# A change to a kernel

A Trainium2 kernel in raw Bass. Each change is traced through the code before it is run; then its result is given, and at the end why.

## The inputs

From the reference program:

~~~python
kernel_name = 'mk_adaln_d1_jaxref_r8_e9f245'
_drawn_inputs = setup_inputs
def setup_inputs(seed: int=0):
    np.random.seed(seed)
    _w = jnp.asarray
    def _L0_attn_setup():
        import jax, jax.numpy as jnp
        import numpy as np
        B, T, D, H = (2, 256, 128, 16)
        DH = D // H
        key = jax.random.key(seed)
        k1, k2, k3 = jax.random.split(key, 3)
        x = jax.random.normal(k1, (B, T, D), dtype=jnp.float32)
        Wqkv = jax.random.normal(k2, (D, 3 * D), dtype=jnp.float32) * (1.0 / np.sqrt(D))
        Wproj = jax.random.normal(k3, (D, D), dtype=jnp.float32) * (1.0 / np.sqrt(D))
        return {'x': x, 'Wqkv': Wqkv, 'Wproj': Wproj}
    _L0_attn_in = _L0_attn_setup()
    def _L0_ffn_setup():
        import jax, jax.numpy as jnp
        import numpy as np
        B, T, D, DFF, E = (4, 256, 128, 512, 8)
        key = jax.random.key(seed)
        ks = jax.random.split(key, 4)
        s_in = 1.0 / np.sqrt(D)
        s_ff = 1.0 / np.sqrt(DFF)
        return {'x': jax.random.normal(ks[0], (B, T, D), dtype=jnp.float32), 'gate_W': jax.random.normal(ks[1], (D, E), dtype=jnp.float32) * s_in, 'gate_b': jnp.zeros((E,), dtype=jnp.float32), 'W1': jax.random.normal(ks[2], (E, D, DFF), dtype=jnp.float32) * s_in, 'b1': jnp.zeros((E, DFF), dtype=jnp.float32), 'W2': jax.random.normal(ks[3], (E, DFF, D), dtype=jnp.float32) * s_ff, 'b2': jnp.zeros((E, D), dtype=jnp.float32)}
    _L0_ffn_in = _L0_ffn_setup()
    _L0_c = _w((lambda *s: np.random.randn(*s).astype(np.float32) * 0.05)(16, 128))
    _L0_wmod = _w((lambda *s: np.random.randn(*s).astype(np.float32) * 0.05)(128, 6 * 128) * 128 ** (-0.5))
    _d = {'L0_attn_x': _L0_attn_in['x'], 'L0_attn_Wqkv': _L0_attn_in['Wqkv'], 'L0_attn_Wproj': _L0_attn_in['Wproj'], 'L0_ffn_gate_W': _L0_ffn_in['gate_W'], 'L0_ffn_gate_b': _L0_ffn_in['gate_b'], 'L0_ffn_W1': _L0_ffn_in['W1'], 'L0_ffn_b1': _L0_ffn_in['b1'], 'L0_ffn_W2': _L0_ffn_in['W2'], 'L0_ffn_b2': _L0_ffn_in['b2'], 'L0_c': _L0_c, 'L0_wmod': _L0_wmod}
    _x0 = _d['L0_attn_x']
    _d['L0_attn_x'] = jax.random.normal(jax.random.fold_in(jax.random.key(seed), 1), (16, 512, 128), dtype=_x0.dtype)
    del _x0
    return _d
def setup_inputs(seed=0):
    import zlib
    import numpy as np
    out = dict(_drawn_inputs(seed))
    spreads = {'L0_ffn_gate_b': (0.0, 0.1), 'L0_ffn_b1': (0.0, 0.483), 'L0_ffn_b2': (0.0, 0.333)}
    factors = {}
    for name, (base, spread) in spreads.items():
        noise = np.random.default_rng([zlib.crc32(name.encode()), seed]).standard_normal(out[name].shape)
        drawn = base * np.exp(spread * noise) if base else spread * noise
        out[name] = jnp.asarray(drawn.astype(out[name].dtype))
    for name, factor in factors.items():
        out[name] = (out[name] * factor).astype(out[name].dtype)
    return out
~~~

## The kernel

This version passes the check below. Parts that the changes do not touch are left out, as marked.

~~~python
from contextlib import ExitStack
import concourse.bass as bass
from concourse import mybir
ALU = mybir.AluOpType
ACT = mybir.ActivationFunctionType
F32 = mybir.dt.float32
BF16 = mybir.dt.bfloat16
I32 = mybir.dt.int32
U32 = mybir.dt.uint32
AX_X = mybir.AxisListType.X
P = 128
PARTS = 3
NEG = -1e30
BANK = 512
EPS = 1e-5
SLOTS = 40
GROUP_SLOTS = 10
AT = {
    "xT": 8, "q": 10, "k": 13, "aT": 16, "v": 18, "proj": 19,
    "h2T": 31, "logit": 33, "logit_T": 35, "rank": 39, "max_T": (28, 7), "pv": (4, 6, 8, 9),
    "hT": 9, "q_f": 11, "q_hi": 12, "k_f": 14, "k_hi": 15, "aT_copy": 17, "v_copy": 19, "neg_copy": (29, 8),
    "h2T_copy": 32, "logit_copy": 34,
# ... lines 23 to 28 left out
def block_kernel(nc, x, Wqkv, Wproj, gate_W, gate_b, W1, b1, W2, b2, c, wmod, out):
    NB, T, D = x.shape
    E = gate_W.shape[1]
    DFF = W1.shape[2]
    H = 16
    DH = D // H
    NT = T // P
    NG = H // 4
    N = NB * T
    SCALE = float(DH) ** -0.5
    ROWS = PARTS * PARTS * DH
    ROWS_MAX = ROWS + PARTS
    CAP = N + P
    SPARE = E * CAP
    RW = 388
    IDX = 3 * D
    TILES = N // P + E
    FC = DFF // P
    RING = 8
    NO_TOKEN = float(2 * N)
    assert T == BANK and D == P and NT == 4 and NG == 4 and NB % 2 == 0 and NB >= 8 and TILES % RING == 0
    parts_d = nc.dram_tensor("parts_d", [2, PARTS, DH, H, T], BF16).ap()
    mod_d = nc.dram_tensor("mod_d", [NB, 4, D], F32).ap()
    rows_d = nc.dram_tensor("rows_d", [E * CAP + P, RW], F32).ap()
    b1_d = nc.dram_tensor("b1_d", [PARTS, E * DFF], BF16).ap()
    b2_d = nc.dram_tensor("b2_d", [PARTS, E * D], BF16).ap()
    ctx = ExitStack()
    with ctx:
        def sb(name, shape, dt=F32):
            return ctx.enter_context(nc.sbuf_tensor(name, shape, dt))
        def psum(name, shape, dt=F32):
            return ctx.enter_context(nc.psum_tensor(name, shape, dt))
        def sem(name):
            return ctx.enter_context(nc.semaphore(name))
        sn_ps = psum("sn_ps", [P, 3, BANK])
        st_ps = psum("st_ps", [P, 2, BANK])
        pv_ps = psum("pv_ps", [P, BANK])
        m0_ps = psum("m0_ps", [P, BANK])
        m1_ps = psum("m1_ps", [P, BANK])
        ident = sb("ident", [P, P])
        ident_b = sb("ident_b", [P, P], BF16)
        causal = sb("causal", [P, P], BF16)
        before = sb("before", [P, P], BF16)
# ... lines 72 to 74 left out
        gate_w = sb("gate_w", [P, 32])
        gate_bias = sb("gate_bias", [P, E])
        rank_of_e = sb("rank_of_e", [P, E])
        w1 = sb("w1", [P, E * DFF])
        ones3 = sb("ones3", [PARTS, P], BF16)
        eps = sb("eps", [P, NT])
        half = sb("half", [P, NT])
# ... lines 82 to 88 left out
        mod_out = sb("mod_out", [NB, 4, D])
        mod_t0 = sb("mod_t0", [NB, D])
        mod_t1 = sb("mod_t1", [NB, D])
        NBIAS = (E * DFF + E * D) // P
        bias_in = sb("bias_in", [P, NBIAS])
        bias_r = sb("bias_r", [P, NBIAS])
        bias_parts = sb("bias_parts", [P, PARTS, NBIAS], BF16)
# ... lines 96 to 106 left out
        kst = [sb(f"kst{i}", [P, H, T], BF16) for i in range(2)]
# ... lines 108 to 110 left out
        HH = H // 2
# ... lines 112 to 139 left out
        base = sb("base", [P, E])
# ... lines 141 to 156 left out
        t_e_i = sb("t_e_i", [1, TILES], I32)
        base_i = sb("base_i", [1, E], I32)
        pad = sb("pad", [P, RW])
        stack_f = qst[0][:, :, :].rearrange("p h t -> p (h t)").bitcast(F32)
        stack_g = qst[1][:, :, :].rearrange("p h t -> p (h t)").bitcast(F32)
        rows = [stack_f[:, i * RW:(i + 1) * RW] for i in range(RING)]
        h2T_b = [stack_f[:, 3200 + i * P:3200 + (i + 1) * P] for i in range(2)]
        ygb = [stack_f[:, 3584 + i * D:3584 + (i + 1) * D] for i in range(2)]
        hg = [stack_g[:, i * DFF:(i + 1) * DFF] for i in range(2)]
        hgT = [stack_g[:, 1024 + i * DFF:1024 + (i + 1) * DFF] for i in range(2)]
        y_b = [stack_g[:, 2048 + i * D:2048 + (i + 1) * D] for i in range(RING)]
        idx_u = sb("idx_u", [P, RING], U32)
        h_ps, gT_ps = sn_ps, st_ps
        y_ps = [sn_ps[:, 2, :], pv_ps[:, :]]
        hT_ps = [m0_ps, m1_ps]
        w2 = kst[0][:, :, :].rearrange("p h t -> p (h t)").bitcast(F32)[:, 0:E * FC * D]
        bias_rows = kst[1][:, :, :].rearrange("p h t -> p (h t)")
        b1p = bias_rows[0:PARTS, 0:E * DFF]
        b2p = bias_rows[0:PARTS, E * DFF:E * (DFF + D)]
        names = """passed const_done ident_done gate_w_zero w_loaded c_loaded c_exp_done silu_done cT_ready cT_done
            modps_ready modn_done modT_ready modT_done modout_done mod_stored bias_loaded bias_step
            bias_stored bias_rows_loaded stacks_ones vaug_ones pv_zero setup_dve
            pad_done wffn_loaded""".split()
        names += """x_loaded ln1_stat ln1_mv rstd1_add rstd1_done xhat_done xT_ready hT_done qk_ready qk_copied
            r1_done qm_done ql_done v_ready v_copied""".split()
# ... lines 182 to 185 left out
            xhat2_done h2m_done h2_done h2T_ready h2T_copied lgT_ready lgT_copied lg_ready lg_read lmax_done
            first_done fmax_done onehot_done rank_ready posm_done posm_sel pos_done base_done pos_u_done idx_moved
            """.split()
        names += """base_i_done tab_step tab_done pads_stored tB_ready tB_copied hB_ready gelu_done gT_ready gT_copied yB_ready
            ygb_done y_done idx_done""".split()
        S = {n: sem(n) for n in names}
        parts_stored = [sem(f"parts_stored{i}") for i in range(2)]
# ... lines 193 to 197 left out
        def after(eng, name, per, b, k):
            s = S[name] if isinstance(name, str) else name
            v = per * b + k
            if isinstance(v, int) and v <= 0:
                return
            eng.wait_ge(s, v)
        def stand(eng):
            eng.sem_inc(S["passed"], 1)
        def after_scatter(eng, b, par):
            after(eng, scattered[par], 32, b - par, 64)
        STACK_DMAS = 4
        block = ctx.enter_context(nc.Block())
        def steps(eng, step):
            for s in range(6):
                step(s, s % 2, s < NB, 1 <= s <= NB, s >= 2, s >= 3)
            with eng.Fori(3, NB // 2) as i:
                step(2 * i, 0, True, True, True, True)
                step(2 * i + 1, 1, True, True, True, True)
            for s in range(NB, NB + 3):
                step(s, s % 2, False, s <= NB, s <= NB + 1, True)
        @block.sync
        def _(sp):
# ... lines 220 to 224 left out
            sp.dma_start(wqkv[:, :], Wqkv).then_inc(S["w_loaded"], 16)
            sp.dma_start(wproj[:, :], Wproj).then_inc(S["w_loaded"], 16)
            sp.dma_start(gate_bias[:, :], gate_b.partition_broadcast(P)).then_inc(S["w_loaded"], 16)
            nb1 = E * DFF // P
            sp.dma_start(bias_in[:, 0:nb1], b1.rearrange("e (a n) -> (e a) n", n=nb1)).then_inc(S["bias_loaded"], 16)
            sp.dma_start(bias_in[:, nb1:NBIAS], b2.rearrange("e (a n) -> (e a) n", n=E * D // P))\
                .then_inc(S["bias_loaded"], 16)
            sp.wait_ge(S["const_done"], 16)
            for i in range(2):
                sp.dma_start(kst[i][ROWS:ROWS_MAX, :, :].rearrange("r h (a n) -> r (h a) n", n=P),
                             ones3[:, :].unsqueeze(1).to_broadcast([PARTS, H * NT, P])).then_inc(S["stacks_ones"], 16)
            sp.wait_ge(S["bias_step"], 5)
            sp.dma_start(b1_d.rearrange("i (p n) -> p i n", p=P), bias_parts[:, :, 0:nb1])\
                .then_inc(S["bias_stored"], 16)
            sp.dma_start(b2_d.rearrange("i (p n) -> p i n", p=P), bias_parts[:, :, nb1:NBIAS])\
                .then_inc(S["bias_stored"], 16)
            sp.wait_ge(S["modout_done"], 1)
            sp.dma_start(mod_d, mod_out[:, :, :]).then_inc(S["mod_stored"], 16)
            sp.wait_ge(S["mod_stored"], 16)
# ... lines 244 to 290 left out
            def load_max(b, par, half):
                after(sp, "neg_copied", 2, b, half + 1)
                sp.dma_start(qst[par][ROWS:ROWS_MAX, HH * half:HH * (half + 1), :], neg_T[:, :])\
                    .then_inc(max_loaded[half], 16)
            def xt_d(b):
                return x[b].rearrange("(t p) d -> p t d", p=P)
            def mod_row(b):
                return mod_d[b]
            sp.dma_start(w1[:, :].rearrange("p (e f) -> p e f", e=E), W1.rearrange("e p f -> p e f"))\
                .then_inc(S["wffn_loaded"], 16)
            steps(sp, step)
            sp.wait_ge(S["st_ready"], SLOTS * (NB - 1))
            sp.dma_start(w2.rearrange("p (e c d) -> p e c d", e=E, c=FC),
                         W2.rearrange("e (c p) d -> p e c d", p=P)).then_inc(S["wffn_loaded"], 16)
            sp.wait_ge(S["st_ready"], SLOTS * NB)
            sp.wait_ge(S["bias_stored"], 32)
            sp.dma_start(b1p, b1_d).then_inc(S["bias_rows_loaded"], 16)
            sp.dma_start(b2p, b2_d).then_inc(S["bias_rows_loaded"], 16)
            sp.wait_ge(S["base_i_done"], 1)
            sp.wait_ge(S["pad_done"], 1)
            for e in range(E):
                row = sp.value_load(base_i[0:1, e:e + 1], min_val=0, max_val=SPARE - P)
                sp.dma_start(rows_d[bass.ds(row, P), :], pad[:, :]).then_inc(S["pads_stored"], 16)
            sp.dma_start(rows_d[SPARE:SPARE + P, :], pad[:, :]).then_inc(S["pads_stored"], 16)
            sp.wait_ge(S["tab_done"], 1)
            for i in range(2):
                after_scatter(sp, NB - 2 + i, i)
            sp.wait_ge(S["pads_stored"], 16 * (E + 1))
            def load(k, r):
                if not isinstance(k, int):
                    after(sp, "y_done", 1, k, 1 - RING)
                    after(sp, "idx_done", 1, k, 1 - RING)
                row = sp.value_load(t_row_i[0:1, bass.ds(k, 1)], min_val=0, max_val=SPARE)
                sp.dma_start(rows[r], rows_d[bass.ds(row, P), :]).then_inc(row_loaded[r], 16)
            for r in range(RING):
                load(r, r)
# ... lines 327 to 374 left out
            def rstd(mv, var, r, add, done, b):
                g.tensor_tensor(var[:, :], mv[:, :, 1], eps[:, :], op=ALU.add).then_inc(S[add], 1)
                after(pool, add, 1, b, 1)
                g.tensor_tensor(r[:, :], var[:, :], half[:, :], op=ALU.pow).then_inc(S[done], 1)
            def split(b, i):
                after(pool, "qk_copied", 4, b, 2 * i + 2)
                g.tensor_tensor(qk_r[:, i, :], qk_f[:, i, :], qk_parts[:, i, 0, :], op=ALU.subtract)\
                    .then_inc(S["r1_done"], 1)
            def split_last(b, i):
                after(pool, "qm_done", 2, b, i + 1)
                g.tensor_tensor(qk_parts[:, i, 2, :], qk_r[:, i, :], qk_parts[:, i, 1, :], op=ALU.subtract)\
                    .then_inc(S["ql_done"], 1)
            def mask(b, pair):
                after(pool, "exp_done", SLOTS, b, 5 * (pair + 1))
                stand(pool)
                v = probs[pair // 2 % 2][:, 5 * (pair % 2):5 * (pair % 2) + 5, :]
                for blocks, n in ((v[:, 0:4:2, 0:P], (2, 1)),
                                  (v[:, 1:5:2, 0:2 * P].rearrange("p a (b n) -> p a b n", b=2), (2, 2)),
                                  (v[:, 4, :].rearrange("p (a n) -> p a n", a=2)[:, :, 0:P], (2, 1))):
                    pat = [[0, n[0]], [0, n[1]], [1, P]] if n[1] > 1 else [[0, n[0]], [1, P]]
                    last = g.affine_select(out=blocks, in_=blocks, compare_op=ALU.is_ge, fill=0.0, base=0,
                                           pattern=pat, channel_multiplier=-1)
                last.then_inc(S["masked"], 1)
            def scatter(b, par, t):
                if t == 0:
                    after(pool, "pos_u_done", 1, b, 1)
                    after(pool, "x1_done", 1, b, 1)
                    after(pool, "h2_done", 1, b, 1)
                    after(pool, "idx_moved", 1, b, 1)
                    stand(pool)
                g.indirect_dma_start(
                    out=rows_d, out_offset=bass.IndirectOffsetOnAxis(ap=pos_u[:, par, t:t + 1], axis=0),
                    in_=pack[par][:, t, :], in_offset=None, bounds_check=E * CAP - 1, oob_is_err=False)\
                    .then_inc(scattered[par], 16)
# ... lines 409 to 456 left out
            def store(k, r, n):
                after(pool, row_loaded[r], 16, n, 16)
                after(pool, out_stored[r], 16, n - 1, 16)
                stand(pool)
                g.tensor_copy(idx_u[:, r:r + 1], rows[r][:, IDX:IDX + 1]).then_inc(S["idx_done"], 1)
                pool.wait_ge(S["idx_done"], k + 1)
                pool.wait_ge(S["y_done"], k + 1)
                stand(pool)
                g.indirect_dma_start(
                    out=out.rearrange("b t d -> (b t) d"),
                    out_offset=bass.IndirectOffsetOnAxis(ap=idx_u[:, r:r + 1], axis=0),
                    in_=y_b[r], in_offset=None, bounds_check=N - 1, oob_is_err=False).then_inc(out_stored[r], 16)
# ... lines 469 to 476 left out
        def _(act):
# ... lines 478 to 481 left out
            def copy_out(dst, src, name):
                a.activation(dst, src, ACT.Copy).then_inc(S[name], 1)
            def exp(b, q):
                gr = q // GROUP_SLOTS
                if q % GROUP_SLOTS == 0:
                    after(act, "pv_ready", NG, b, gr - 1)
                after(act, "st_ready", SLOTS, b, q + 1)
                a.activation(probs[gr % 2][:, q % GROUP_SLOTS, :], st_ps[:, q % 2, :], ACT.Exp, scale=SCALE)\
                    .then_inc(S["exp_done"], 1)
            def pv_copy(b, gr):
                after(act, "pv_ready", NG, b, gr + 1)
                after(act, "pvT_ready", NG, b, gr - 1)
                copy_out(pvs[:, gr % 2, :], pv_ps[:, :], "pv_copied")
# ... lines 495 to 543 left out
            def gelu(k, r):
                act.wait_ge(S["hB_ready"], k + 1)
                if not (isinstance(k, int) and k < 2):
                    after(act, "gT_ready", 1, k, -1)
                a.activation(hg[r], h_ps[:, r, :], ACT.Gelu).then_inc(S["gelu_done"], 1)
            gelu(0, 0)
            gelu(1, 1)
            with act.Fori(1, TILES // 2) as n:
# ... lines 552 to 554 left out
        def _(pe):
            t_ = nc.tensor
            def mm(o, l, r, start=True, stop=True):
                return t_.matmul(o, l, r, start=start, stop=stop, skip_group_check=True)
            pe.wait_ge(S["const_done"], 16)
            pe.wait_ge(S["silu_done"], 1)
            t_.transpose(m0_ps[:, 0:NB], c_silu[:, :], ident[0:NB, 0:NB]).then_inc(S["cT_ready"], 1)
            pe.wait_ge(S["cT_done"], 1)
            mm(m0_ps[0:NB, :], c_T[:, :], wmod_sb[:, 0:BANK])
            mm(m1_ps[0:NB, 0:6 * D - BANK], c_T[:, :], wmod_sb[:, BANK:6 * D]).then_inc(S["modps_ready"], 1)
            for i in range(6):
                last = mm(pv_ps[:, i * NB:(i + 1) * NB], wmod_sb[:, i * D:(i + 1) * D], c_T[:, :])
            last.then_inc(S["modT_ready"], 1)
            pe.wait_ge(S["modn_done"], 2)
            pe.wait_ge(S["modT_done"], 2)
            pe.wait_ge(S["w_loaded"], 64)
            pe.wait_ge(S["stacks_ones"], 32)
            pe.wait_ge(S["vaug_ones"], 2)
            pe.wait_ge(S["pv_zero"], 1)
            def sn_unit(b, par, u):
                gr, pair, k = u // GROUP_SLOTS, u // 5, u % 5
# ... lines 576 to 581 left out
                for hd, t, col in parts:
# ... lines 583 to 585 left out
                    last = mm(o[:, col + t * P:col + (t + 1) * P], ident_b[:, :], causal[:, :], start=False)
                last.then_inc(S["sn_ready"], 1)
            def st_unit(b, par, u):
                pair, k = u // 5, u % 5
# ... lines 590 to 600 left out
            def pv(b, par, gr, j):
                if j == 0:
                    after(pe, "masked", H // 2, b, 2 * gr + 2)
                    after(pe, "pv_copied", NG, b, gr)
                    after(pe, "v_copied", 1, b, 1)
                for hd in range(4):
                    base_u, X = 5 * (hd // 2), hd % 2
                    u, col = {0: (2 * X, 0), 1: (2 * X + 1, P), 2: (4, 2 * P * X), 3: (2 * X + 1, 0)}[j]
                    last = mm(pv_ps[32 * hd:32 * hd + DH + 1, j * P:T], vaug[par][:, j, 4 * gr + hd, :],
                              probs[gr % 2][:, base_u + u, col:col + T - j * P], start=j == 0, stop=j == NT - 1)
                if j == NT - 1:
                    last.then_inc(S["pv_ready"], 1)
            def pv_transpose(b, gr):
                after(pe, "pv_copied", NG, b, gr + 1)
                for t in range(NT):
                    last = t_.transpose(m1_ps[:, t * P:(t + 1) * P], pvs[:, gr % 2, t * P:(t + 1) * P], ident[:, :])
                last.then_inc(S["pvT_ready"], 1)
            def four_transposes(ps, src, name):
                for t in range(NT):
                    last = t_.transpose(ps[:, t * P:(t + 1) * P], src[:, t, :], ident[:, :])
                last.then_inc(S[name], 1)
            def step(s, p, qkv, mx, soft, close):
                for q in range(SLOTS):
# ... lines 624 to 675 left out
                    if close:
# ... lines 677 to 702 left out
                        if q == AT["rank"]:
                            after(pe, "onehot_done", 1, b, 1)
                            after(pe, "lg_read", 1, b, 1)
                            for t in range(NT + 1):
# ... lines 707 to 709 left out
                                if t < NT:
                                    last = mm(o, before[:, :], onehot[:, t, :], start=t == 0)
                            last.then_inc(S["rank_ready"], 1)
                    if mx:
                        sn_unit(s - 1, 1 - p, q)
# ... lines 715 to 722 left out
                            pv(s - 2, p, gr, j)
            steps(pe, step)
            pe.wait_ge(S["wffn_loaded"], 32)
            pe.wait_ge(S["bias_rows_loaded"], 32)
            pe.wait_ge(S["tab_done"], 1)
            def load_expert(k):
                return pe.value_load(t_e_i[0:1, bass.ds(k, 1)], min_val=0, max_val=E - 1)
            def turn(k, rb, n):
                r = rb % 2
                after(pe, row_loaded[rb], 16, n, 16)
                if not (isinstance(k, int) and k < 2):
                    after(pe, "tB_copied", 1, k, -1)
                t_.transpose(hT_ps[r][:, 0:P], rows[rb][:, 0:D], ident[:, :]).then_inc(S["tB_ready"], 1)
            def up(k, r):
                e = load_expert(k)
                if not (isinstance(k, int) and k < 2):
                    after(pe, "gelu_done", 1, k, -1)
                mm(h_ps[:, r, :], ones3[:, :], b1p[:, bass.ds(e * DFF, DFF)], stop=False)
                after(pe, "tB_copied", 1, k, 1)
                mm(h_ps[:, r, :], h2T_b[r], w1[:, bass.ds(e * DFF, DFF)], start=False).then_inc(S["hB_ready"], 1)
            def turn_hidden(k, r):
                after(pe, "gelu_done", 1, k, 1)
                if not (isinstance(k, int) and k < 2):
                    after(pe, "gT_copied", 1, k, -1)
                for f in range(FC):
                    last = t_.transpose(gT_ps[:, r, f * P:(f + 1) * P], hg[r][:, f * P:(f + 1) * P], ident[:, :])
                last.then_inc(S["gT_ready"], 1)
            def down(k, r):
                e = load_expert(k)
                if not (isinstance(k, int) and k < 2):
                    after(pe, "ygb_done", 1, k, -1)
                mm(y_ps[r][:, 0:D], ones3[:, :], b2p[:, bass.ds(e * D, D)], stop=False)
                after(pe, "gT_copied", 1, k, 1)
                for f in range(FC):
                    last = mm(y_ps[r][:, 0:D], hgT[r][:, f * P:(f + 1) * P],
                              w2[:, bass.ds(e * (FC * D) + f * D, D)], start=False, stop=f == FC - 1)
                last.then_inc(S["yB_ready"], 1)
            for k in range(RING):
                turn(k, k, 0)
                if k >= 2:
                    up(k - 2, k % 2)
                if k >= 3:
                    turn_hidden(k - 3, (k - 3) % 2)
                if k >= 4:
                    down(k - 4, k % 2)
            with pe.Fori(1, TILES // RING) as n:
                for r in range(RING):
                    turn(RING * n + r, r, n)
                    up(RING * n + r - 2, r % 2)
                    turn_hidden(RING * n + r - 3, (r + 1) % 2)
                    down(RING * n + r - 4, r % 2)
            for k in range(TILES, TILES + 4):
                if k < TILES + 2:
                    up(k - 2, k % 2)
                if k < TILES + 3:
                    turn_hidden(k - 3, (k - 3) % 2)
                down(k - 4, k % 2)
        @block.vector
        def _(dve):
            v = nc.vector
            dve.wait_ge(S["c_exp_done"], 1)
            dve.wait_ge(S["c_loaded"], 32)
            v.tensor_scalar(c_exp[:, :], c_exp[:, :], 1.0, None, op0=ALU.add).then_inc(S["setup_dve"], 1)
            dve.wait_ge(S["setup_dve"], 1)
            v.reciprocal(c_exp[:, :], c_exp[:, :]).then_inc(S["setup_dve"], 1)
            dve.wait_ge(S["setup_dve"], 2)
            v.tensor_tensor(c_silu[:, :], c_in[:, :], c_exp[:, :], op=ALU.mult).then_inc(S["silu_done"], 1)
            dve.wait_ge(S["cT_ready"], 1)
            v.tensor_copy(c_T[:, :], m0_ps[:, 0:NB]).then_inc(S["cT_done"], 1)
            dve.wait_ge(S["modps_ready"], 1)
            flat = mod_n[:, :, :].rearrange("b s d -> b (s d)")
            v.tensor_copy(flat[:, 0:BANK], m0_ps[0:NB, :]).then_inc(S["modn_done"], 1)
            v.tensor_copy(flat[:, BANK:6 * D], m1_ps[0:NB, 0:6 * D - BANK]).then_inc(S["modn_done"], 1)
            dve.wait_ge(S["modT_ready"], 1)
            v.tensor_copy(modT[:, :, :].rearrange("p s b -> p (s b)"), pv_ps[:, 0:6 * NB])\
# ... lines 798 to 803 left out
            for src, dst in ((2, 0), (5, 3)):
                v.tensor_scalar(mod_t0[:, :], mod_n[:, src, :], 0.0, 2.0, op0=ALU.is_ge, op1=ALU.mult)\
                    .then_inc(S["setup_dve"], 1)
                v.scalar_tensor_tensor(out=mod_t1[:, :], in0=mod_n[:, src, :], scalar=-1.0, in1=mod_n[:, src, :],
                                       op0=ALU.mult, op1=ALU.max).then_inc(S["setup_dve"], 1)
                n0 += 2
                dve.wait_ge(S["setup_dve"], n0)
                v.tensor_scalar(mod_t1[:, :], mod_t1[:, :], 0.25, None, op0=ALU.max).then_inc(S["setup_dve"], 1)
                n0 += 1
                dve.wait_ge(S["setup_dve"], n0)
                v.scalar_tensor_tensor(out=mod_out[:, dst, :], in0=mod_t0[:, :], scalar=-1.0, in1=mod_t1[:, :],
                                       op0=ALU.add, op1=ALU.mult).then_inc(S["setup_dve"], 1)
                n0 += 1
                dve.wait_ge(S["setup_dve"], n0)
            v.tensor_scalar(mod_out[:, 1, :], mod_n[:, 4, :], 1.0, None, op0=ALU.add).then_inc(S["setup_dve"], 1)
            v.tensor_copy(mod_out[:, 2, :], mod_n[:, 3, :]).then_inc(S["setup_dve"], 1)
            dve.wait_ge(S["setup_dve"], n0 + 2)
            v.tensor_copy(mod_t0[:, :], mod_out[:, 2, :]).then_inc(S["modout_done"], 1)
            dve.wait_ge(S["bias_loaded"], 32)
            v.tensor_copy(bias_parts[:, 0, :], bias_in[:, :]).then_inc(S["bias_step"], 1)
            dve.wait_ge(S["bias_step"], 1)
            v.tensor_tensor(bias_r[:, :], bias_in[:, :], bias_parts[:, 0, :], op=ALU.subtract)\
                .then_inc(S["bias_step"], 1)
            dve.wait_ge(S["bias_step"], 2)
            v.tensor_copy(bias_parts[:, 1, :], bias_r[:, :]).then_inc(S["bias_step"], 1)
            dve.wait_ge(S["bias_step"], 3)
            v.tensor_tensor(bias_parts[:, 2, :], bias_r[:, :], bias_parts[:, 1, :], op=ALU.subtract)\
# ... lines 831 to 833 left out
            def layer_stats(src, tiles, stats, stat):
                for t in tiles:
                    v.bn_stats(stats[:, t, :], src(t)).then_inc(S[stat], 1)
            def layer_mv(stats, mv, stat, mvd, b):
                after(dve, stat, NT, b, NT)
                stand(dve)
                for t in range(NT):
                    v.bn_aggr(mv[:, t, :], stats[:, t, :]).then_inc(S[mvd], 1)
            def normalise(dst, src, tiles, mv, r, name):
                for t in tiles:
                    v.tensor_scalar(dst[:, t, :], src(t), mv[:, t, 0:1], r[:, t:t + 1],
                                    op0=ALU.subtract, op1=ALU.mult).then_inc(S[name], 1)
            def divide(b, gr):
                after(dve, "pvT_ready", NG, b, gr + 1)
                m = m1_ps[:, :].rearrange("p (t h d) -> p t h d", t=NT, h=4)
                v.reciprocal(rsum[:, :, :], m[:, :, :, DH]).then_inc(S["rsum_done"], 1)
                after(dve, "rsum_done", NG, b, gr + 1)
                if gr == 0:
                    after(dve, "aT_ready", 1, b - 1, 1)
                v.tensor_tensor(attn[:, :, 4 * gr:4 * gr + 4, :], m[:, :, :, 0:DH],
                                rsum[:, :, :].unsqueeze(3).to_broadcast([P, NT, 4, DH]), op=ALU.mult)\
                    .then_inc(S["pvn_done"], 1)
            def row_maxima(b, half):
                after(dve, "sn_read", 2 * SLOTS, b, SLOTS * (half + 1))
                by_head = rmax[:, :, HH * half:HH * (half + 1)].rearrange("p t (a x) -> p t a x", x=2)
                bm = bmax[:, 4 * half:4 * half + 4, :, :]
                v.tensor_reduce(by_head[:, 3, :, :], bm[:, :, 0:4:2, :], axis=AX_X, op=ALU.max)\
                    .then_inc(S["rmax_done"], 1)
                v.tensor_reduce(by_head[:, 2, :, :], bm[:, :, 1:5:2, 1:4], axis=AX_X, op=ALU.max)\
                    .then_inc(S["rmax_done"], 1)
                v.tensor_reduce(by_head[:, 1, :, :], bm[:, :, 4, :].rearrange("p a (x k) -> p a x k", x=2),
                                axis=AX_X, op=ALU.max).then_inc(S["rmax_done"], 1)
                v.tensor_copy(by_head[:, 0, :, :], bm[:, :, 1:5:2, 0]).then_inc(S["rmax_done"], 1)
# ... lines 867 to 982 left out
            def link(ins):
                n[0] += 1
                ins.then_inc(S["tab_step"], 1)
                dve.wait_ge(S["tab_step"], n[0])
            v.tensor_copy(base_i[:, :], base[0:1, :]).then_inc(S["base_i_done"], 1)
# ... lines 988 to 1005 left out
            link(v.tensor_scalar(t_e_i[:, :], t_e[:, :], float(E - 1), None, op0=ALU.min))
            v.tensor_copy(t_b[:, :], t_e[:, :]).then_inc(S["tab_done"], 1)
            def tile_in(k, r):
                dve.wait_ge(S["tB_ready"], k + 1)
                if not (isinstance(k, int) and k < 2):
                    after(dve, "hB_ready", 1, k, -1)
                v.tensor_copy(h2T_b[r], hT_ps[r][:, 0:P]).then_inc(S["tB_copied"], 1)
            def tile_hidden(k, r):
                dve.wait_ge(S["gT_ready"], k + 1)
                if not (isinstance(k, int) and k < 2):
                    after(dve, "yB_ready", 1, k, -1)
                v.tensor_copy(hgT[r], gT_ps[:, r, :]).then_inc(S["gT_copied"], 1)
            def tile_close(k, rb, n):
                r = rb % 2
                dve.wait_ge(S["yB_ready"], k + 1)
                after(dve, row_loaded[rb], 16, n, 16)
                v.tensor_tensor(ygb[r], y_ps[r][:, 0:D], rows[rb][:, 2 * D:3 * D], op=ALU.mult)\
                    .then_inc(S["ygb_done"], 1)
                dve.wait_ge(S["ygb_done"], k + 1)
                if not (isinstance(n, int) and n == 0):
                    after(dve, out_stored[rb], 16, n - 1, 16)
                v.tensor_tensor(y_b[rb], ygb[r], rows[rb][:, D:2 * D], op=ALU.add).then_inc(S["y_done"], 1)
            for k in range(RING):
                tile_in(k, k % 2)
                if k >= 3:
                    tile_hidden(k - 3, (k - 3) % 2)
                if k >= 4:
                    tile_close(k - 4, k - 4, 0)
            with dve.Fori(1, TILES // RING) as n:
                for r in range(RING):
                    tile_in(RING * n + r, r % 2)
                    tile_hidden(RING * n + r - 3, (r + 1) % 2)
                    tile_close(RING * n + r - 4, (r - 4) % RING, n if r >= 4 else n - 1)
            for k in range(TILES, TILES + 4):
                if k < TILES + 3:
                    tile_hidden(k - 3, (k - 3) % 2)
                tile_close(k - 4, (k - 4) % RING, TILES // RING - 1)
_INS = ["L0_attn_x", "L0_attn_Wqkv", "L0_attn_Wproj", "L0_ffn_gate_W", "L0_ffn_gate_b", "L0_ffn_W1", "L0_ffn_b1",
        "L0_ffn_W2", "L0_ffn_b2", "L0_c", "L0_wmod"]
def kernel(**inputs):
    import numpy as _np
    import concourse.bacc as _bacc
    from concourse import mybir as _mybir
    from concourse.bass_utils import run_bass_kernel_spmd as _run
    nc = _bacc.Bacc("TRN2", target_bir_lowering=False, num_devices=1)
    arrays, args = {}, []
    for name in _INS:
        a = _np.ascontiguousarray(inputs[name])
        arrays[f"in_{name}_dram"] = a
        args.append(nc.dram_tensor(f"in_{name}_dram", a.shape, _mybir.dt.from_np(a.dtype), kind="ExternalInput").ap())
    shape = inputs["L0_attn_x"].shape
    args.append(nc.dram_tensor("out_0_dram", shape, F32, kind="ExternalOutput").ap())
    block_kernel(nc, *args)
    r = _run(nc, [arrays], core_ids=[0])
    return r.results[0]["out_0_dram"]
~~~

## The check

Each version is built for the chip and then run in the instruction-level simulator with its race detector on. The run must end, and the outputs must be finite and agree with the reference within bounds. A version can fail by a data race, a semaphore race, a deadlock, NaN or inf, wrong values, a read of memory that it has not written, or a refusal by the build. The simulator fills memory that was never written with NaN and refuses most reads of bytes that still belong to an earlier tile. The race detector takes semaphore waits and drains, with what follows from them, as order. Queue order serves between TensorE's matmuls and transposes, except in the row-tile case below; on another engine it does not order a compute instruction's write after an earlier compute instruction's read, whatever the distance. It also counts as data races, when nothing orders them, two engines on one PSUM bank and 32-partition quadrant, reads included; two matmuls from different row tiles of one tiling mode into one bank and quadrant; and two Pool instructions in which different Q7 cores both read or both write the same 16 partitions, the cores being counted from each operand's start partition. A wait on an engine's compute instruction covers its earlier compute instructions. Most reads of SBUF or PSUM bytes last written under another tensor's name are refused, padding included.

## Change 1, to the kernel above

~~~diff
--- before.py
+++ after.py
@@ -44,13 +44,13 @@
     IDX = 3 * D
     TILES = N // P + E
     FC = DFF // P
+    UP = DFF + FC
     RING = 8
     NO_TOKEN = float(2 * N)
     assert T == BANK and D == P and NT == 4 and NG == 4 and NB % 2 == 0 and NB >= 8 and TILES % RING == 0
     parts_d = nc.dram_tensor("parts_d", [2, PARTS, DH, H, T], BF16).ap()
     mod_d = nc.dram_tensor("mod_d", [NB, 4, D], F32).ap()
     rows_d = nc.dram_tensor("rows_d", [E * CAP + P, RW], F32).ap()
-    b1_d = nc.dram_tensor("b1_d", [PARTS, E * DFF], BF16).ap()
     b2_d = nc.dram_tensor("b2_d", [PARTS, E * D], BF16).ap()
     ctx = ExitStack()
     with ctx:
@@ -75,7 +75,7 @@
         gate_w = sb("gate_w", [P, 32])
         gate_bias = sb("gate_bias", [P, E])
         rank_of_e = sb("rank_of_e", [P, E])
-        w1 = sb("w1", [P, E * DFF])
+        w1 = sb("w1", [P, E * UP])
         ones3 = sb("ones3", [PARTS, P], BF16)
         eps = sb("eps", [P, NT])
         half = sb("half", [P, NT])
@@ -89,7 +89,8 @@
         mod_out = sb("mod_out", [NB, 4, D])
         mod_t0 = sb("mod_t0", [NB, D])
         mod_t1 = sb("mod_t1", [NB, D])
-        NBIAS = (E * DFF + E * D) // P
+        NBIAS = E * D // P
+        b1_in = sb("b1_in", [E * FC, P])
         bias_in = sb("bias_in", [P, NBIAS])
         bias_r = sb("bias_r", [P, NBIAS])
         bias_parts = sb("bias_parts", [P, PARTS, NBIAS], BF16)
@@ -162,20 +163,17 @@
         rows = [stack_f[:, i * RW:(i + 1) * RW] for i in range(RING)]
         h2T_b = [stack_f[:, 3200 + i * P:3200 + (i + 1) * P] for i in range(2)]
         ygb = [stack_f[:, 3584 + i * D:3584 + (i + 1) * D] for i in range(2)]
-        hg = [stack_g[:, i * DFF:(i + 1) * DFF] for i in range(2)]
-        hgT = [stack_g[:, 1024 + i * DFF:1024 + (i + 1) * DFF] for i in range(2)]
-        y_b = [stack_g[:, 2048 + i * D:2048 + (i + 1) * D] for i in range(RING)]
+        hgT = [stack_g[:, i * DFF:(i + 1) * DFF] for i in range(2)]
+        w1_b = [stack_g[:, 1024 + i * UP:1024 + (i + 1) * UP] for i in range(2)]
+        y_b = [stack_g[:, 2176 + i * D:2176 + (i + 1) * D] for i in range(RING)]
         idx_u = sb("idx_u", [P, RING], U32)
-        h_ps, gT_ps = sn_ps, st_ps
-        y_ps = [sn_ps[:, 2, :], pv_ps[:, :]]
+        h_ps, y_ps = sn_ps, st_ps
         hT_ps = [m0_ps, m1_ps]
         w2 = kst[0][:, :, :].rearrange("p h t -> p (h t)").bitcast(F32)[:, 0:E * FC * D]
-        bias_rows = kst[1][:, :, :].rearrange("p h t -> p (h t)")
-        b1p = bias_rows[0:PARTS, 0:E * DFF]
-        b2p = bias_rows[0:PARTS, E * DFF:E * (DFF + D)]
+        b2p = kst[1][:, :, :].rearrange("p h t -> p (h t)")[0:PARTS, 0:E * D]
         names = """passed const_done ident_done gate_w_zero w_loaded c_loaded c_exp_done silu_done cT_ready cT_done
             modps_ready modn_done modT_ready modT_done modout_done mod_stored bias_loaded bias_step
-            bias_stored bias_rows_loaded stacks_ones vaug_ones pv_zero setup_dve
+            bias_stored bias_rows_loaded b1_loaded b1T_ready b1_placed stacks_ones vaug_ones pv_zero setup_dve
             pad_done wffn_loaded""".split()
         names += """x_loaded ln1_stat ln1_mv rstd1_add rstd1_done xhat_done xT_ready hT_done qk_ready qk_copied
             r1_done qm_done ql_done v_ready v_copied""".split()
@@ -186,7 +184,7 @@
             xhat2_done h2m_done h2_done h2T_ready h2T_copied lgT_ready lgT_copied lg_ready lg_read lmax_done
             first_done fmax_done onehot_done rank_ready posm_done posm_sel pos_done base_done pos_u_done idx_moved
             """.split()
-        names += """base_i_done tab_step tab_done pads_stored tB_ready tB_copied hB_ready gelu_done gT_ready gT_copied yB_ready
+        names += """base_i_done tab_step tab_done w1_copied spare_stored pads_stored tB_ready tB_copied hB_ready gelu_done yB_ready
             ygb_done y_done idx_done""".split()
         S = {n: sem(n) for n in names}
         parts_stored = [sem(f"parts_stored{i}") for i in range(2)]
@@ -225,19 +223,14 @@
             sp.dma_start(wqkv[:, :], Wqkv).then_inc(S["w_loaded"], 16)
             sp.dma_start(wproj[:, :], Wproj).then_inc(S["w_loaded"], 16)
             sp.dma_start(gate_bias[:, :], gate_b.partition_broadcast(P)).then_inc(S["w_loaded"], 16)
-            nb1 = E * DFF // P
-            sp.dma_start(bias_in[:, 0:nb1], b1.rearrange("e (a n) -> (e a) n", n=nb1)).then_inc(S["bias_loaded"], 16)
-            sp.dma_start(bias_in[:, nb1:NBIAS], b2.rearrange("e (a n) -> (e a) n", n=E * D // P))\
-                .then_inc(S["bias_loaded"], 16)
+            sp.dma_start(b1_in[:, :], b1.rearrange("e (c p) -> (e c) p", p=P)).then_inc(S["b1_loaded"], 16)
+            sp.dma_start(bias_in[:, :], b2.rearrange("e (a n) -> (e a) n", n=NBIAS)).then_inc(S["bias_loaded"], 16)
             sp.wait_ge(S["const_done"], 16)
             for i in range(2):
                 sp.dma_start(kst[i][ROWS:ROWS_MAX, :, :].rearrange("r h (a n) -> r (h a) n", n=P),
                              ones3[:, :].unsqueeze(1).to_broadcast([PARTS, H * NT, P])).then_inc(S["stacks_ones"], 16)
             sp.wait_ge(S["bias_step"], 5)
-            sp.dma_start(b1_d.rearrange("i (p n) -> p i n", p=P), bias_parts[:, :, 0:nb1])\
-                .then_inc(S["bias_stored"], 16)
-            sp.dma_start(b2_d.rearrange("i (p n) -> p i n", p=P), bias_parts[:, :, nb1:NBIAS])\
-                .then_inc(S["bias_stored"], 16)
+            sp.dma_start(b2_d.rearrange("i (p n) -> p i n", p=P), bias_parts[:, :, :]).then_inc(S["bias_stored"], 16)
             sp.wait_ge(S["modout_done"], 1)
             sp.dma_start(mod_d, mod_out[:, :, :]).then_inc(S["mod_stored"], 16)
             sp.wait_ge(S["mod_stored"], 16)
@@ -296,26 +289,26 @@
                 return x[b].rearrange("(t p) d -> p t d", p=P)
             def mod_row(b):
                 return mod_d[b]
-            sp.dma_start(w1[:, :].rearrange("p (e f) -> p e f", e=E), W1.rearrange("e p f -> p e f"))\
+            sp.dma_start(w1[:, :].rearrange("p (e f) -> p e f", e=E)[:, :, 0:DFF], W1.rearrange("e p f -> p e f"))\
                 .then_inc(S["wffn_loaded"], 16)
+            sp.wait_ge(S["pad_done"], 1)
+            sp.dma_start(rows_d[SPARE:SPARE + P, :], pad[:, :]).then_inc(S["spare_stored"], 16)
             steps(sp, step)
             sp.wait_ge(S["st_ready"], SLOTS * (NB - 1))
             sp.dma_start(w2.rearrange("p (e c d) -> p e c d", e=E, c=FC),
                          W2.rearrange("e (c p) d -> p e c d", p=P)).then_inc(S["wffn_loaded"], 16)
             sp.wait_ge(S["st_ready"], SLOTS * NB)
-            sp.wait_ge(S["bias_stored"], 32)
-            sp.dma_start(b1p, b1_d).then_inc(S["bias_rows_loaded"], 16)
+            sp.wait_ge(S["bias_stored"], 16)
             sp.dma_start(b2p, b2_d).then_inc(S["bias_rows_loaded"], 16)
             sp.wait_ge(S["base_i_done"], 1)
-            sp.wait_ge(S["pad_done"], 1)
             for e in range(E):
                 row = sp.value_load(base_i[0:1, e:e + 1], min_val=0, max_val=SPARE - P)
                 sp.dma_start(rows_d[bass.ds(row, P), :], pad[:, :]).then_inc(S["pads_stored"], 16)
-            sp.dma_start(rows_d[SPARE:SPARE + P, :], pad[:, :]).then_inc(S["pads_stored"], 16)
             sp.wait_ge(S["tab_done"], 1)
             for i in range(2):
                 after_scatter(sp, NB - 2 + i, i)
-            sp.wait_ge(S["pads_stored"], 16 * (E + 1))
+            sp.wait_ge(S["pads_stored"], 16 * E)
+            sp.wait_ge(S["spare_stored"], 16)
             def load(k, r):
                 if not isinstance(k, int):
                     after(sp, "y_done", 1, k, 1 - RING)
@@ -544,8 +537,12 @@
             def gelu(k, r):
                 act.wait_ge(S["hB_ready"], k + 1)
                 if not (isinstance(k, int) and k < 2):
-                    after(act, "gT_ready", 1, k, -1)
-                a.activation(hg[r], h_ps[:, r, :], ACT.Gelu).then_inc(S["gelu_done"], 1)
+                    after(act, "yB_ready", 1, k, -1)
+                stand(act)
+                for f in range(FC):
+                    last = a.activation(hgT[r][:, f * P:(f + 1) * P], h_ps[:, r, f * P:(f + 1) * P], ACT.Gelu,
+                                        bias=w1_b[r][:, DFF + f:DFF + f + 1])
+                last.then_inc(S["gelu_done"], 1)
             gelu(0, 0)
             gelu(1, 1)
             with act.Fori(1, TILES // 2) as n:
@@ -567,6 +564,8 @@
             last.then_inc(S["modT_ready"], 1)
             pe.wait_ge(S["modn_done"], 2)
             pe.wait_ge(S["modT_done"], 2)
+            pe.wait_ge(S["b1_loaded"], 16)
+            t_.transpose(m1_ps[:, 0:E * FC], b1_in[:, :], ident[0:E * FC, 0:E * FC]).then_inc(S["b1T_ready"], 1)
             pe.wait_ge(S["w_loaded"], 64)
             pe.wait_ge(S["stacks_ones"], 32)
             pe.wait_ge(S["vaug_ones"], 2)
@@ -723,7 +722,7 @@
                             pv(s - 2, p, gr, j)
             steps(pe, step)
             pe.wait_ge(S["wffn_loaded"], 32)
-            pe.wait_ge(S["bias_rows_loaded"], 32)
+            pe.wait_ge(S["bias_rows_loaded"], 16)
             pe.wait_ge(S["tab_done"], 1)
             def load_expert(k):
                 return pe.value_load(t_e_i[0:1, bass.ds(k, 1)], min_val=0, max_val=E - 1)
@@ -734,27 +733,20 @@
                     after(pe, "tB_copied", 1, k, -1)
                 t_.transpose(hT_ps[r][:, 0:P], rows[rb][:, 0:D], ident[:, :]).then_inc(S["tB_ready"], 1)
             def up(k, r):
-                e = load_expert(k)
                 if not (isinstance(k, int) and k < 2):
                     after(pe, "gelu_done", 1, k, -1)
-                mm(h_ps[:, r, :], ones3[:, :], b1p[:, bass.ds(e * DFF, DFF)], stop=False)
                 after(pe, "tB_copied", 1, k, 1)
-                mm(h_ps[:, r, :], h2T_b[r], w1[:, bass.ds(e * DFF, DFF)], start=False).then_inc(S["hB_ready"], 1)
-            def turn_hidden(k, r):
-                after(pe, "gelu_done", 1, k, 1)
-                if not (isinstance(k, int) and k < 2):
-                    after(pe, "gT_copied", 1, k, -1)
                 for f in range(FC):
-                    last = t_.transpose(gT_ps[:, r, f * P:(f + 1) * P], hg[r][:, f * P:(f + 1) * P], ident[:, :])
-                last.then_inc(S["gT_ready"], 1)
+                    last = mm(h_ps[:, r, f * P:(f + 1) * P], w1_b[r][:, f * P:(f + 1) * P], h2T_b[r])
+                last.then_inc(S["hB_ready"], 1)
             def down(k, r):
                 e = load_expert(k)
                 if not (isinstance(k, int) and k < 2):
                     after(pe, "ygb_done", 1, k, -1)
-                mm(y_ps[r][:, 0:D], ones3[:, :], b2p[:, bass.ds(e * D, D)], stop=False)
-                after(pe, "gT_copied", 1, k, 1)
+                mm(y_ps[:, r, 0:D], ones3[:, :], b2p[:, bass.ds(e * D, D)], stop=False)
+                after(pe, "gelu_done", 1, k, 1)
                 for f in range(FC):
-                    last = mm(y_ps[r][:, 0:D], hgT[r][:, f * P:(f + 1) * P],
+                    last = mm(y_ps[:, r, 0:D], hgT[r][:, f * P:(f + 1) * P],
                               w2[:, bass.ds(e * (FC * D) + f * D, D)], start=False, stop=f == FC - 1)
                 last.then_inc(S["yB_ready"], 1)
             for k in range(RING):
@@ -762,21 +754,16 @@
                 if k >= 2:
                     up(k - 2, k % 2)
                 if k >= 3:
-                    turn_hidden(k - 3, (k - 3) % 2)
-                if k >= 4:
-                    down(k - 4, k % 2)
+                    down(k - 3, (k + 1) % 2)
             with pe.Fori(1, TILES // RING) as n:
                 for r in range(RING):
                     turn(RING * n + r, r, n)
                     up(RING * n + r - 2, r % 2)
-                    turn_hidden(RING * n + r - 3, (r + 1) % 2)
-                    down(RING * n + r - 4, r % 2)
-            for k in range(TILES, TILES + 4):
+                    down(RING * n + r - 3, (r + 1) % 2)
+            for k in range(TILES, TILES + 3):
                 if k < TILES + 2:
                     up(k - 2, k % 2)
-                if k < TILES + 3:
-                    turn_hidden(k - 3, (k - 3) % 2)
-                down(k - 4, k % 2)
+                down(k - 3, (k + 1) % 2)
         @block.vector
         def _(dve):
             v = nc.vector
@@ -819,7 +806,10 @@
             v.tensor_copy(mod_out[:, 2, :], mod_n[:, 3, :]).then_inc(S["setup_dve"], 1)
             dve.wait_ge(S["setup_dve"], n0 + 2)
             v.tensor_copy(mod_t0[:, :], mod_out[:, 2, :]).then_inc(S["modout_done"], 1)
-            dve.wait_ge(S["bias_loaded"], 32)
+            dve.wait_ge(S["b1T_ready"], 1)
+            v.tensor_copy(w1[:, :].rearrange("p (e f) -> p e f", e=E)[:, :, DFF:UP],
+                          m1_ps[:, 0:E * FC].rearrange("p (e c) -> p e c", e=E)).then_inc(S["b1_placed"], 1)
+            dve.wait_ge(S["bias_loaded"], 16)
             v.tensor_copy(bias_parts[:, 0, :], bias_in[:, :]).then_inc(S["bias_step"], 1)
             dve.wait_ge(S["bias_step"], 1)
             v.tensor_tensor(bias_r[:, :], bias_in[:, :], bias_parts[:, 0, :], op=ALU.subtract)\
@@ -1006,40 +996,36 @@
             link(v.tensor_scalar(t_e_i[:, :], t_e[:, :], float(E - 1), None, op0=ALU.min))
             v.tensor_copy(t_b[:, :], t_e[:, :]).then_inc(S["tab_done"], 1)
             def tile_in(k, r):
-                dve.wait_ge(S["tB_ready"], k + 1)
+                e = dve.value_load(t_e_i[0:1, bass.ds(k, 1)], min_val=0, max_val=E - 1)
                 if not (isinstance(k, int) and k < 2):
                     after(dve, "hB_ready", 1, k, -1)
+                    after(dve, "gelu_done", 1, k, -1)
+                stand(dve)
+                v.tensor_copy(w1_b[r], w1[:, bass.ds(e * UP, UP)]).then_inc(S["w1_copied"], 1)
+                dve.wait_ge(S["tB_ready"], k + 1)
+                dve.wait_ge(S["w1_copied"], k + 1)
                 v.tensor_copy(h2T_b[r], hT_ps[r][:, 0:P]).then_inc(S["tB_copied"], 1)
-            def tile_hidden(k, r):
-                dve.wait_ge(S["gT_ready"], k + 1)
-                if not (isinstance(k, int) and k < 2):
-                    after(dve, "yB_ready", 1, k, -1)
-                v.tensor_copy(hgT[r], gT_ps[:, r, :]).then_inc(S["gT_copied"], 1)
             def tile_close(k, rb, n):
                 r = rb % 2
                 dve.wait_ge(S["yB_ready"], k + 1)
                 after(dve, row_loaded[rb], 16, n, 16)
-                v.tensor_tensor(ygb[r], y_ps[r][:, 0:D], rows[rb][:, 2 * D:3 * D], op=ALU.mult)\
+                v.tensor_tensor(ygb[r], y_ps[:, r, 0:D], rows[rb][:, 2 * D:3 * D], op=ALU.mult)\
                     .then_inc(S["ygb_done"], 1)
                 dve.wait_ge(S["ygb_done"], k + 1)
                 if not (isinstance(n, int) and n == 0):
                     after(dve, out_stored[rb], 16, n - 1, 16)
                 v.tensor_tensor(y_b[rb], ygb[r], rows[rb][:, D:2 * D], op=ALU.add).then_inc(S["y_done"], 1)
+            dve.wait_ge(S["wffn_loaded"], 32)
             for k in range(RING):
                 tile_in(k, k % 2)
                 if k >= 3:
-                    tile_hidden(k - 3, (k - 3) % 2)
-                if k >= 4:
-                    tile_close(k - 4, k - 4, 0)
+                    tile_close(k - 3, k - 3, 0)
             with dve.Fori(1, TILES // RING) as n:
                 for r in range(RING):
                     tile_in(RING * n + r, r % 2)
-                    tile_hidden(RING * n + r - 3, (r + 1) % 2)
-                    tile_close(RING * n + r - 4, (r - 4) % RING, n if r >= 4 else n - 1)
-            for k in range(TILES, TILES + 4):
-                if k < TILES + 3:
-                    tile_hidden(k - 3, (k - 3) % 2)
-                tile_close(k - 4, (k - 4) % RING, TILES // RING - 1)
+                    tile_close(RING * n + r - 3, (r - 3) % RING, n if r >= 3 else n - 1)
+            for k in range(TILES - 3, TILES):
+                tile_close(k, k % RING, TILES // RING - 1)
 _INS = ["L0_attn_x", "L0_attn_Wqkv", "L0_attn_Wproj", "L0_ffn_gate_W", "L0_ffn_gate_b", "L0_ffn_W1", "L0_ffn_b1",
         "L0_ffn_W2", "L0_ffn_b2", "L0_c", "L0_wmod"]
 def kernel(**inputs):
~~~

### Trace

**Step 1. Hunks in order.**
- `UP = DFF + FC` is 512 + 4 = 516. `b1_d` goes.
- `w1` grows to 8·516 = 4128 columns.
- `NBIAS` falls from 40 to 8, and `b1_in` [32, 128] is new.
- `stack_g` is re-cut into `hgT`, `w1_b` and `y_b`. `hg` goes. `y_ps` moves to `st_ps`, and `b2p` to the start of `kst[1]`.
- Semaphores `b1_loaded`, `b1T_ready`, `b1_placed`, `w1_copied` and `spare_stored` come; `gT_ready` and `gT_copied` go.
- SP has new bias loads, a strided `w1` load, an earlier spare-row store and new counts.
- ACT runs four biased Gelus straight into `hgT`.
- PE gains a `b1` transpose, `up` in transposed form and a three-deep schedule without `turn_hidden`.
- DVE places `b1` columns, copies one expert's weights per tile and closes at distance 3.

**Step 2. Space and layout.** Per partition, `w1` adds 128 B and `b1_in` 512 B; the bias tensors give back 128 + 128 + 192 B. Growth is 192 B. In `stack_g` (16·512 bf16 = 4096 fp32), `hgT` takes 0..1024, `w1_b` 1024..2056 and `y_b` 2176..3200. Nothing overlaps or overruns.

**Step 3. Does the arithmetic hold?** `b1_in[e*4+c, p]` is b1[e, 128c+p]. The transpose gives `m1_ps[p, e*4+c]`, and DVE copies it to `w1[p, e, 512+c]`. `mm(h_ps[:, r, f*P:...], w1_b[r][:, f*P:...], h2T_b[r])` yields W1 chunkᵀ times h2ᵀ, so partition is hidden unit and column is token. `bias=w1_b[r][:, DFF+f:DFF+f+1]` is then b1[e, 128f+p], per partition as an ACTIVATE takes it. `hgT` [hidden, token] is the stationary operand that `down` needs. Four `start=True` matmuls share one bank, but each is a group alone. The Trainium skill's PSUM page says `first_mm` clears bits and not data, so the earlier columns survive. Values agree.

**Step 4. Who writes `w1` before the copy reads it?** The DMA writes columns 0:512 of each expert and DVE writes 512:516; the bytes are disjoint. DVE executes `dve.wait_ge(S["wffn_loaded"], 32)` before the first `tile_in`, the total of the w1 and w2 DMAs. For the DVE-written columns `b1_placed` is waited on nowhere printed. The Trainium skill's VectorE page warns that same-engine read-after-write is not safe by itself. However, DVE soon waits `bias_step >= 1` on its own later instruction, and that wait covers the earlier copy. Both halves are ordered.

**Step 5. Can `m1_ps` be overwritten while `b1` is read?** The transpose follows `modn_done >= 2`, so the earlier DVE read of `m1_ps` has ended. PE does not wait for `b1_placed` afterwards. In `steps`, s = 0 has only the qkv part; its first transpose is "xT" at slot 8, of data that DVE's `normalise` produces, after the setup on that queue. The exact wait is in left-out lines, but the names `xhat_done` and `xT_ready` show the dependence. A wait on that later DVE instruction covers the copy. No bank conflict is visible.

**Step 6. Setup cycle?** DVE waits for `b1T_ready`; PE needs `modn_done`, `modT_done` (both earlier on DVE) and `b1_loaded`, issued by SP ahead of its waits. SP's wait on `bias_step` 5 then follows from DVE. No cycle.

**Step 7. The spare store before `steps`.** `sp.wait_ge(S["pad_done"], 1)` now precedes the loop. The increment is in left-out lines; its name stands in the set-up list, and nothing printed makes it depend on the loop. Rows SPARE..SPARE+127 lie above the scatter's `bounds_check=E * CAP - 1`, and above the pads, whose row is at most SPARE − 128. Loads wait for `pads_stored` 128 and `spare_stored` 16: eight DMAs and one.

**Step 8. b2 counts.** One store raises `bias_stored` to 16, one load raises `bias_rows_loaded` to 16, and both waits ask 16. b2 in pieces of n = 8 fills 128 partitions, and `b2_d` has 128·8 = 1024 per part. `kst[1]` is overwritten after `st_ready` SLOTS·NB.

**Step 9. First write of `w1_b` into `qst[1]`.** `tile_in(0)` writes before any `tB_ready` wait. Could PE still be reading `qst[1]`? Score units of batch NB−1 run at s = NB+1. The rank matmuls of that batch run at s = NB+2, and their `rank_ready` feeds the counts behind `base` and `t_e_i`. The table is built from these, so DVE already stands behind those PE reads, and behind the DMAs that PE waited for. The middle of that chain is left out; its data dependence closes it.

**Step 10. Reuse of `w1_b`, `h2T_b`, `hgT`, PSUM.** At k = 2, `tile_in` waits `hB_ready >= 1` and `gelu_done >= 1`: up(0) and gelu(0), the two readers of `w1_b[0]`. At k = 10 the values are 9 and 9; at 71, 70 and 70. It then waits `w1_copied >= k+1` before `tB_copied`, so `up` and, through `hB_ready`, `gelu` see the copy. `gelu(k)` waits `yB_ready >= k-1`, so down(k−2) has read `hgT[r]`. `up(k)` waits `gelu_done >= k-1` for the h bank. `down(k)` waits `ygb_done >= k-1` for the y bank. For k < 2 the `st_ps` banks were last read by `exp`; `exp_done` leads to `masked`, which PE awaited in `pv`. Each bank has one user at a time.

**Step 11. Expert index.** `dve.value_load` reads `t_e_i`, whose last write goes through `link`, which waits for `tab_step`. `e*UP` reaches at most 3612, ending at 4128. Legal and in bounds.

**Step 12. Steady-state cycle?** PE trip k: turn(k), up(k−2), down(k−3). DVE trip k: tile_in(k), tile_close(k−3). tile_in(k) needs turn(k), up(k−2), gelu(k−2). The last needs down(k−4), from PE trip k−1. down(k−3) precedes tile_close(k−3) and needs tile_close(k−5). up(k−2) needs tile_in(k−2). Every dependence goes to an earlier point. A load of tile k needs close(k−8), from DVE trip k−5.

**Step 13. Trip edges.** The DVE prologue closes 0..4. At n = 1, r = 0..2 close 5, 6, 7 with n−1 = 0, and the `out_stored` wait is 0. r = 3 closes tile 8 in slot 0 with `row_loaded` 32. The tail closes 69, 70, 71 in slots 5, 6, 7 with n = 8. PE's tail runs up(70), up(71), down(69..71); parity (k+1)%2 equals (k−3)%2. All 72 tiles are covered.

**Step 14. `ygb[r]` rewrite.** The add of tile k−2 precedes tile k−1's multiply, whose `ygb_done` DVE awaited, so the read is over.

**Step 15. Weighing.** No fault was found. The riskiest new access is the early DVE write of `w1_b` over `qst[1]`, closed by the table's dependence on the last `rank_ready`; next is the missing `b1_placed` wait, closed by later DVE waits. The left-out `pad_done` increment and those chains are the remaining doubt. The forecast is a pass.

Verdict before the run: it passes the check (chance of passing: 82 in 100).

### Result

The version passed the check.

## Why change 1 passed

A near version was refused by the build:

~~~text
AssertionError: ran out of SBUF while allocating tensor pad (dt.float32[128, 388]); need 1552B, have 1152B (base=228192, top=229344)
  line 1043, in kernel: block_kernel(nc, *args)
  line 161, in block_kernel: pad = sb("pad", [P, RW])
  line 58, in sb: return ctx.enter_context(nc.sbuf_tensor(name, shape, dt))
~~~

From that version to this one (the hunks that bear on the fault; one other is left out):

~~~diff
--- before.py
+++ after.py
@@ -92,5 +92,4 @@
         NBIAS = E * D // P
         b1_in = sb("b1_in", [E * FC, P])
-        b2_rows = sb("b2_rows", [PARTS, E * D], BF16)
         bias_in = sb("bias_in", [P, NBIAS])
         bias_r = sb("bias_r", [P, NBIAS])
@@ -172,5 +171,5 @@
         hT_ps = [m0_ps, m1_ps]
         w2 = kst[0][:, :, :].rearrange("p h t -> p (h t)").bitcast(F32)[:, 0:E * FC * D]
-        b2p = b2_rows[:, :]
+        b2p = kst[1][:, :, :].rearrange("p h t -> p (h t)")[0:PARTS, 0:E * D]
         names = """passed const_done ident_done gate_w_zero w_loaded c_loaded c_exp_done silu_done cT_ready cT_done
             modps_ready modn_done modT_ready modT_done modout_done mod_stored bias_loaded bias_step
@@ -293,20 +292,22 @@
             sp.dma_start(w1[:, :].rearrange("p (e f) -> p e f", e=E)[:, :, 0:DFF], W1.rearrange("e p f -> p e f"))\
                 .then_inc(S["wffn_loaded"], 16)
+            sp.wait_ge(S["pad_done"], 1)
+            sp.dma_start(rows_d[SPARE:SPARE + P, :], pad[:, :]).then_inc(S["spare_stored"], 16)
             steps(sp, step)
             sp.wait_ge(S["st_ready"], SLOTS * (NB - 1))
             sp.dma_start(w2.rearrange("p (e c d) -> p e c d", e=E, c=FC),
                          W2.rearrange("e (c p) d -> p e c d", p=P)).then_inc(S["wffn_loaded"], 16)
+            sp.wait_ge(S["st_ready"], SLOTS * NB)
             sp.wait_ge(S["bias_stored"], 16)
             sp.dma_start(b2p, b2_d).then_inc(S["bias_rows_loaded"], 16)
             sp.wait_ge(S["base_i_done"], 1)
-            sp.wait_ge(S["pad_done"], 1)
             for e in range(E):
                 row = sp.value_load(base_i[0:1, e:e + 1], min_val=0, max_val=SPARE - P)
                 sp.dma_start(rows_d[bass.ds(row, P), :], pad[:, :]).then_inc(S["pads_stored"], 16)
-            sp.dma_start(rows_d[SPARE:SPARE + P, :], pad[:, :]).then_inc(S["pads_stored"], 16)
             sp.wait_ge(S["tab_done"], 1)
             for i in range(2):
                 after_scatter(sp, NB - 2 + i, i)
-            sp.wait_ge(S["pads_stored"], 16 * (E + 1))
+            sp.wait_ge(S["pads_stored"], 16 * E)
+            sp.wait_ge(S["spare_stored"], 16)
             def load(k, r):
                 if not isinstance(k, int):
~~~

The version holds on two counts: space and order.

Space: in the near version `b2_rows = sb("b2_rows", [PARTS, E * D], BF16)` takes 8·128·2 = 2048 B of every partition, although only three partitions use it. The message says `pad` needs 1552 B and 1152 B is left. The passing version drops that tensor and lays `b2p` over `kst[1]`, so 1152 + 2048 = 3200 B are free at that point, and 1648 B remain after `pad`. The message and the allocation rule decide this.

Order: the alias makes the b2 load overwrite key rows that the score matmuls read. `sp.wait_ge(S["st_ready"], SLOTS * NB)`, absent in the near version, holds the load until the last of them; the run shows nothing about that line, since the build stopped first.

In the new expert loop the tightest place is `w1_b[r]`, read by both PE and ACT. `after(dve, "hB_ready", 1, k, -1)` and `after(dve, "gelu_done", 1, k, -1)` cover both readers of tile k−2 before it is rewritten, and `dve.wait_ge(S["w1_copied"], k + 1)` stands before `tB_copied`, which `up` awaits.

The trace in hindsight. The forecast was right. Steps 10 and 12 decided it: every reuse of `w1_b`, `hgT` and the banks has a wait on its last reader. Step 2 is right as a sum: 128 + 512 − 448 = 192 B, but it never formed the total, which the near version shows was within a few KiB of the limit. Step 8 named the `kst[1]` wait without testing it further. Steps 5, 7 and 9 rested on left-out lines: the wait before the first transpose, the `pad_done` increment and the chain from `rank_ready` to the table. The pass settles these for the simulator; a chip run is not run.

To carry over. When a change adds a tensor on few partitions, count its full free size against every partition's remaining space; when it is laid over an older buffer instead, find the wait on that buffer's last reader.
